# A change to a kernel

A Trainium2 kernel in Tile. Each change is traced through the code before it is run; then its result is given, and at the end why.

## The reference

~~~python
import numpy as np
import jax
import jax.numpy as jnp
def _softmax(x, axis=-1):
    return jax.nn.softmax(x, axis=axis)
def _gelu(x):
    return jax.nn.gelu(x, approximate=True)
def _silu(x):
    return jax.nn.silu(x)
def _sigmoid(x):
    return jax.nn.sigmoid(x)
def _layernorm(x, axis=-1, eps=1e-5):
    m = jnp.mean(x, axis=axis, keepdims=True)
    v = jnp.var(x, axis=axis, keepdims=True)
    return (x - m) / jnp.sqrt(v + eps)
def _scatter_add(tgt, idx, src, axis=0):
    return tgt.at[idx].add(src)
def _segment_sum(src, seg, n):
    return jax.ops.segment_sum(src, seg, n)
kernel_name = 'mk_adj_seq_d1_adj_256_870abe'
def setup_inputs(seed: int = 0):
    np.random.seed(seed)
    _w = jnp.asarray
    def _rec_inputs():
        import jax
        import jax.numpy as jnp
        _gk = jax.random.key(seed)
        x = -9.806e-05 + 1 * jax.random.normal(jax.random.fold_in(_gk, 1), (16, 1024, 256), jnp.float32)
        _a = jax.random.bernoulli(jax.random.fold_in(_gk, 2), 0.00390625, (1024, 1024))
        _a = jnp.logical_or(_a, jnp.swapaxes(_a, -1, -2))
        _a = jnp.logical_or(_a, jnp.eye(1024, dtype=bool))
        _af = _a.astype(jnp.float32)
        _af = _af * jax.random.uniform(jax.random.fold_in(_gk, 3), (1024, 1024), jnp.float32, 0.05, 0.189921)
        adj = _af
        return x, adj
    x, adj = _rec_inputs()
    def _L0_gnn_setup():
        import jax, jax.numpy as jnp
        import numpy as np
        B, C, D = (16, 128, 256)
        key = jax.random.key(seed)
        ks = jax.random.split(key, 12)
        s = 0.05
        return {'h_t': jax.random.normal(ks[0], (B, C, D), jnp.float32), 'A_a': jax.random.normal(ks[1], (C, C), jnp.float32) * s, 'A_m': jax.random.normal(ks[2], (C, C), jnp.float32) * s, 'W1': jax.random.normal(ks[3], (2 * D, D), jnp.float32) * s, 'b1': jax.random.normal(ks[4], (D,), jnp.float32) * s, 'W2': jax.random.normal(ks[5], (D, 1), jnp.float32) * s, 'b2': jax.random.normal(ks[6], (1,), jnp.float32) * s, 'Wa': jax.random.normal(ks[7], (D, D), jnp.float32) * s, 'ba': jax.random.normal(ks[8], (D,), jnp.float32) * s, 'Wm': jax.random.normal(ks[9], (D, D), jnp.float32) * s, 'bm': jax.random.normal(ks[10], (D,), jnp.float32) * s, 'beta1': jnp.float32(1.0), 'beta2': jnp.float32(1.0), 'beta3': jnp.float32(1.0)}
    _L0_gnn_all = _L0_gnn_setup()
    _L0_gnn_in = {k: v for k, v in _L0_gnn_all.items() if k in ('W1', 'b1', 'W2', 'b2', 'Wa', 'ba', 'Wm', 'bm', 'beta1', 'beta2', 'beta3', )}
    del _L0_gnn_all
    return {
        "x": x,
        "adj": adj,
        "L0_gnn_W1": _L0_gnn_in["W1"],
        "L0_gnn_b1": _L0_gnn_in["b1"],
        "L0_gnn_W2": _L0_gnn_in["W2"],
        "L0_gnn_b2": _L0_gnn_in["b2"],
        "L0_gnn_Wa": _L0_gnn_in["Wa"],
        "L0_gnn_ba": _L0_gnn_in["ba"],
        "L0_gnn_Wm": _L0_gnn_in["Wm"],
        "L0_gnn_bm": _L0_gnn_in["bm"],
        "L0_gnn_beta1": _L0_gnn_in["beta1"],
        "L0_gnn_beta2": _L0_gnn_in["beta2"],
        "L0_gnn_beta3": _L0_gnn_in["beta3"],
    }
def reference(x, adj, L0_gnn_W1, L0_gnn_b1, L0_gnn_W2, L0_gnn_b2, L0_gnn_Wa, L0_gnn_ba, L0_gnn_Wm, L0_gnn_bm, L0_gnn_beta1, L0_gnn_beta2, L0_gnn_beta3):
    import jax
    import jax.numpy as jnp
    def _L0_gnn_ref(h_t, A_a, A_m, W1, b1, W2, b2, Wa, ba, Wm, bm, beta1, beta2, beta3):
        import jax, jax.numpy as jnp
        import numpy as np
        B, C, D = (16, 128, 256)
        d = h_t.shape[-1]
        pre_u = jnp.einsum('bud,dk->buk', h_t, W1[:d])
        pre_v = jnp.einsum('bvd,dk->bvk', h_t, W1[d:])
        hidden = jax.nn.relu(pre_u[:, :, None, :] + pre_v[:, None, :, :] + b1)
        S = jax.nn.sigmoid(jnp.einsum('buvk,ko->buvo', hidden, W2)[..., 0] + b2[0])
        a_t = jnp.einsum('buv,bud->bvd', S * A_a, h_t)
        m_t = jnp.einsum('uv,bud->bvd', A_m, h_t) * h_t
        z_t = beta1 * h_t + beta2 * (jnp.einsum('bvd,de->bve', a_t, Wa) + ba) + beta3 * (jnp.einsum('bvd,de->bve', m_t, Wm) + bm)
        return z_t
    x = _L0_gnn_ref(x, adj, adj, L0_gnn_W1, L0_gnn_b1, L0_gnn_W2, L0_gnn_b2, L0_gnn_Wa, L0_gnn_ba, L0_gnn_Wm, L0_gnn_bm, L0_gnn_beta1, L0_gnn_beta2, L0_gnn_beta3)
    return x
~~~

## The kernel

This version passes the check below.

~~~python
from contextlib import ExitStack
import concourse.bass as bass
import concourse.tile as tile
from concourse import bass_isa, mybir
from concourse._compat import with_exitstack
FP = mybir.dt.float32
FR = mybir.dt.float32r
I32 = mybir.dt.int32
AF = mybir.ActivationFunctionType
ALU = mybir.AluOpType
AX = mybir.AxisListType
P = 128
@with_exitstack
def kernel_body(
    ctx: ExitStack,
    tc: tile.TileContext,
    x: bass.AP,
    xT: bass.AP,
    adj: bass.AP,
    adjT: bass.AP,
    W1: bass.AP,
    b1: bass.AP,
    W2: bass.AP,
    b2: bass.AP,
    Wa: bass.AP,
    ba: bass.AP,
    Wm: bass.AP,
    bm: bass.AP,
    beta1: bass.AP,
    beta2: bass.AP,
    beta3: bass.AP,
    out: bass.AP,
):
    nc = tc.nc
    B, N, D = x.shape
    NT = N // P
    DC = D // P
    GB = 4
    NG = B // GB
    GD = GB * D
    W = 64
    NW = P // W
    TW = 5
    E = TW * P
    S = 24
    U = W // 2
    Q = 4
    V = W // Q
    QUARTERS = [[0], [0, 1], [1, 2], [2, 3], [3]]
    RC = 5 + S
    BIG = float(N * N)
    assert D == 256 and DC == 2 and NW == 2 and S % 8 == 0 and TW == Q + 1
    const = ctx.enter_context(tc.tile_pool(name="const", bufs=1))
    dram = ctx.enter_context(tc.tile_pool(name="dram", bufs=1, space=bass.MemoryType.DRAM))
    table = [dram.tile([N, 2 * GD], FP, name=f"table{g}") for g in range(NG)]
    adj_flat = adjT.rearrange("v (u one) -> (v u) one", one=1)
    x_rows = x.rearrange("b n d -> n b d")
    xT_rows = xT.rearrange("b (c p) n -> p (b c) n", p=P)
    def load_rows(src, n, name, engine=nc.scalar, at_=None):
        t = const.tile([P, n], FP, name=name) if at_ is None else at_
        engine.dma_start(t, bass.AP(tensor=src.tensor, offset=src.offset, ap=[[0, P], [1, n]]))
        return t
    def load_weights(src, name, engine=nc.scalar):
        t = const.tile([P, DC, D], FP, name=name)
        engine.dma_start(t, src.rearrange("(c p) k -> p c k", p=P))
        return t
    w_u = load_weights(W1[0:D], "w_u")
    def fixed(shape, name, dt=FP):
        return const.tile(shape, dt, name=name)
    ones = fixed([P, 2], "ones")
    nc.vector.memset(ones[:, 0:1], 1.0)
    nc.vector.memset(ones[:, 1:2], -1.0)
    nc.scalar.activation(fixed([P, 2], "gated"), ones, AF.Sigmoid)
    ukey = fixed([P, N], "ukey")
    nc.vector.tensor_tensor_scan(ukey, ones[:, 0:1].to_broadcast([P, N]), ones[:, 1:2].to_broadcast([P, N]),
                                 float(N + 1), ALU.mult, ALU.add)
    upto = fixed([P, E], "upto")
    nc.vector.tensor_scalar(upto, ukey[:, :E], -1.0, float(N), ALU.mult, ALU.add)
    rows32 = fixed([P, 32], "rows32")
    nc.vector.transpose(rows32, upto[:, :32])
    row = rows32[:, 0:1]
    for q in range(1, P // 32):
        sl = slice(32 * q, 32 * q + 32)
        nc.vector.tensor_scalar(row[sl], row[sl], float(32 * q), None, ALU.add)
    late = fixed([P, 1], "late")
    nc.vector.tensor_scalar(late, row, float(W), None, ALU.is_ge)
    soon = fixed([P, 1], "soon")
    nc.vector.tensor_scalar(soon, row, float(W), None, ALU.is_lt)
    MID = TW // 2
    inw = fixed([P, 1], "inw")
    nc.vector.scalar_tensor_tensor(inw, late, -float(W), row, ALU.mult, ALU.add)
    from_q = fixed([P, NW * Q + 1], "from_q")
    nc.vector.tensor_scalar(from_q, upto[:, :NW * Q + 1], float(V), row, ALU.mult, ALU.is_le)
    hv = fixed([P, NW, Q, 1], "hv")
    nc.vector.tensor_tensor(hv.rearrange("p w q one -> p (w q one)"), from_q[:, :-1], from_q[:, 1:], ALU.subtract)
    mine = fixed([P, Q], "mine")
    nc.vector.tensor_tensor(mine, hv[:, 0, :, 0], hv[:, 1, :, 0], ALU.add)
    upper = fixed([P, 1], "upper")
    nc.vector.tensor_scalar(upper, inw, float(U), None, ALU.is_ge)
    since = fixed([P, 1], "since")
    nc.vector.scalar_tensor_tensor(since, upper, 2.0, mine[:, 1:2], ALU.mult, ALU.add)
    nc.vector.tensor_tensor(since, since, mine[:, 3:4], ALU.add)
    nc.vector.tensor_scalar(since, since, float(P), None, ALU.mult)
    until = fixed([P, 1], "until")
    nc.vector.tensor_scalar(until, since, float(2 * P), None, ALU.add)
    base = fixed([P, 1], "base")
    nc.vector.tensor_scalar(base, upper, float(E), None, ALU.mult)
    low_ = fixed([P, 1], "low_")
    nc.vector.tensor_scalar(low_, mine[:, 1:2], float(P), None, ALU.mult)
    second_ = fixed([P, 1], "second_")
    nc.vector.tensor_scalar(second_, mine[:, 2:3], float(P), None, ALU.mult)
    high_ = fixed([P, 1], "high_")
    nc.vector.tensor_scalar(high_, second_, -1.0, float(E), ALU.mult, ALU.add)
    sums = fixed([P, 4, NW, Q, V], "sums")
    ahead = sums[:, 0].rearrange("p w q v -> p (w q) v")
    same = hv.rearrange("p w q one -> p (w q) one").to_broadcast([P, NW * Q, V])
    nc.vector.memset(sums[:, 1:], 0.0)
    nc.vector.tensor_scalar(ahead, upto[:, :P].rearrange("p (q v) -> p q v", v=V), row, None, ALU.is_gt)
    nc.vector.tensor_tensor(ahead, ahead, same, ALU.mult)
    def of(q, n=1):
        return hv[:, :, q:q + n, :].to_broadcast([P, NW, n, V])
    nc.vector.tensor_tensor(sums[:, 0, :, 2:, :], sums[:, 0, :, 2:, :], of(2, 2), ALU.subtract)
    nc.vector.tensor_copy(sums[:, 1, :, 1:2, :], of(0))
    nc.vector.tensor_scalar(sums[:, 1, :, 2:3, :], of(3), -1.0, None, ALU.mult)
    nc.vector.tensor_copy(sums[:, 2, :, 2:3, :], of(1))
    nc.vector.tensor_tensor(sums[:, 3, :, 2:3, :], of(0), of(1), ALU.add)
    slot_of = fixed([P, NW, TW], "slot_of")
    for w in range(NW):
        nc.vector.tensor_scalar(slot_of[:, w, :], upto[:, :TW], float(P), row, ALU.mult, ALU.add)
    ident = fixed([P, P], "ident")
    nc.vector.tensor_scalar(ident, upto[:, :P], row, None, ALU.is_equal)
    place = upto[:, :W].rearrange("p (q v) -> p q v", v=V)
    slot, nth = upto, upto[:, :S]
    unit = fixed([P, P], "unit", FR)
    nc.vector.tensor_scalar(unit, upto[:, :P], 0.0, None, ALU.is_ge)
    edge = fixed([P, 1], "edge")
    nc.vector.tensor_scalar(edge, inw, 0.0, None, ALU.is_equal)
    def spread(parts, v):
        nc.vector.tensor_copy(parts, v)
        nc.vector.tensor_tensor(parts[W:], v[W:], parts[W:].bitcast(FP), ALU.subtract)
        nc.vector.tensor_scalar(parts, parts.bitcast(FP), edge, None, ALU.mult)
    b1_p = fixed([P, D], "b1_p", FR)
    bias_p = fixed([P, D], "bias_p", FR)
    uidx = const.tile([P, NT * NW, TW], I32, name="uidx")
    vidx = const.tile([P, NT * NW, TW], I32, name="vidx")
    val = const.tile([P, NT * NW, TW], FP, name="val")
    onehot = const.tile([P, NT * NW, 2 * Q, V], mybir.dt.bfloat16, name="onehot")
    whose = const.tile([P, NT * NW, E], mybir.dt.uint8, name="whose")
    thr = const.tile([P, NT], FP, name="thr")
    rest = const.tile([P, NT], FP, name="rest")
    nc.gpsimd.memset(val, 0.0)
    turns = const.tile([P, NT + 1], I32, name="turns")
    main = ctx.enter_context(ExitStack())
    gat = main.enter_context(tc.tile_pool(name="gat", bufs=1))
    one = main.enter_context(tc.tile_pool(name="one", bufs=1))
    big = main.enter_context(tc.tile_pool(name="big", bufs=2))
    hts = main.enter_context(tc.tile_pool(name="hts", bufs=NT + 2))
    hta = main.enter_context(tc.tile_pool(name="hta", bufs=2))
    wk = main.enter_context(tc.tile_pool(name="wk", bufs=3))
    lst = ExitStack()
    lists_done = lst.close
    lst = lst.enter_context(tc.tile_pool(name="lst", bufs=1))
    psc = main.enter_context(tc.tile_pool(name="psc", bufs=2, space=bass.MemoryType.PSUM))
    psa = main.enter_context(tc.tile_pool(name="psa", bufs=1, space=bass.MemoryType.PSUM))
    psm = main.enter_context(tc.tile_pool(name="psm", bufs=2, space=bass.MemoryType.PSUM))
    def small(name):
        return psm.tile([P, 512], FP, name="misc")
    def aside(vt):
        return psc.tile([P, GD], FP, name="pc") if vt < EARLY - 1 else small("pl")
    NF = 7
    at_slot, free = {}, list(range(NF))
    EARLY = 4
    fetched = []
    for i in range(NF):
        fetched.append(gat.tile([P, 2 * GD], FP, name=f"fetched{i}"))
    def lists(vt):
        key = fetched[vt + 1][:, :N] if vt < EARLY else lst.tile([P, N], FP, name="key", bufs=1)
        (nc.sync if vt < EARLY else nc.gpsimd).dma_start(key, adjT[vt * P:(vt + 1) * P, :])
        yield "load"
        R = lst.tile([P, RC], FP, name="R", bufs=4)
        top = R[:, 5:5 + S]
        count = lst.tile([P, 1], FP, name="count", bufs=4)
        unread = whose[:, vt * NW:(vt + 1) * NW, :].rearrange("p w e -> p (w e)")[:, :N]
        for c in range(0, N, N if vt < EARLY else N // 2):
            c = slice(c, c + (N if vt < EARLY else N // 2))
            nc.vector.scalar_tensor_tensor(key[:, c], key[:, c], 0.0, ukey[:, c], ALU.not_equal, ALU.mult)
            yield "op"
        yield "slot"
        nc.scalar.activation(unread, key, AF.Sign, accum_out=count)
        yield "cut"
        cand = lst.tile([P, N // P, 8], FP, name="cand", bufs=2)
        for c in range(N // P):
            nc.vector.max(cand[:, c, :], key[:, c * P:(c + 1) * P])
            if c < N // P - 1:
                yield "op"
        yield "cut"
        cut = lst.tile([P, 1], FP, name="cut", bufs=2)
        nc.vector.tensor_reduce(cut, cand[:, :, 7], AX.X, ALU.max)
        yield "op"
        keys = cand.rearrange("p c e -> p (c e)")
        nc.vector.scalar_tensor_tensor(keys, keys, cut, keys, ALU.is_ge, ALU.mult)
        yield "op"
        for s in range(0, S, 8):
            nc.vector.max(top[:, s:s + 8], keys)
            yield "op"
            if s + 8 < S:
                nc.vector.scalar_tensor_tensor(keys, keys, top[:, s + 7:s + 8], keys, ALU.is_lt, ALU.mult)
                yield "op"
        used = lst.tile([P, S], FP, name="used", bufs=4)
        nc.vector.tensor_scalar(used, top, 0.0, None, ALU.is_gt, ALU.add, accum_out=R[:, 0:1])
        yield "op"
        nc.vector.tensor_scalar(R[:, 2:3], row, float(N), float(vt * P * N), ALU.mult, ALU.add)
        yield "op"
        nc.vector.memset(R[:, 3:4], 1.0)
        yield "op"
        nc.vector.tensor_copy(R[:, 4:5], inw)
        yield "step"
        pw = aside(vt)
        for i in range(4):
            nc.tensor.matmul(pw[:, i:i + 1], sums[:, i].rearrange("p w q v -> p (w q v)"), R[:, 0:1],
                             start=True, stop=True)
        yield "wait"
        first = R[:, 1:2]
        from_ = lst.tile([P, 1], FP, name="from", bufs=4)
        nc.vector.tensor_scalar(from_, pw[:, 1:2], base, low_, ALU.add, ALU.max)
        yield "op"
        nc.vector.scalar_tensor_tensor(first, from_, high_, pw[:, 0:1], ALU.min, ALU.add)
        yield "op"
        nc.vector.tensor_scalar(from_, pw[:, 2:3], second_, since, ALU.add, ALU.max)
        yield "op"
        nc.vector.tensor_tensor(from_, pw[:, 3:4], from_, ALU.max)
        yield "op"
        held = lst.tile([P, 1], FP, name="held", bufs=4)
        nc.vector.tensor_scalar(held, first, -1.0, until, ALU.mult, ALU.add)
        yield "op"
        nc.vector.tensor_scalar(held, held, 0.0, R[:, 0:1], ALU.max, ALU.min)
        yield "op"
        nc.vector.scalar_tensor_tensor(held, first, from_, held, ALU.is_ge, ALU.mult)
        yield "op"
        nc.vector.tensor_tensor(R[:, 0:1], held, first, ALU.add)
        yield "op"
        nc.vector.tensor_tensor(rest[:, vt:vt + 1], count, held, ALU.subtract)
        yield "cut"
        mark = lst.tile([P, E], FP, name="made", bufs=1)
        nc.vector.tensor_scalar(mark, slot, R[:, 0:1], None, ALU.is_lt)
        yield "op"
        none = lst.tile([P, 1], FP, name="none", bufs=4)
        nc.vector.tensor_scalar(none, held, 0.0, float(N + 1), ALU.is_equal, ALU.mult)
        yield "op"
        nc.vector.tensor_scalar(held, held, -1.0, None, ALU.add)
        yield "op"
        nc.vector.scalar_tensor_tensor(mark, slot, first, mark, ALU.is_ge, ALU.mult)
        yield "op"
        last = lst.tile([P, 1], FP, name="last", bufs=4)
        nc.vector.scalar_tensor_tensor(used, nth, held, top, ALU.is_equal, ALU.mult, accum_out=last)
        yield "op"
        nc.vector.tensor_tensor(thr[:, vt:vt + 1], last, none, ALU.add)
        yield "op"
        RR = lst.tile([P, NW, RC], FP, name="RR", bufs=2)
        few = lst.tile([P, E], mybir.dt.uint8, name="few", bufs=2)
        yield "slot"
        for w, mine in enumerate((soon, late)):
            nc.vector.tensor_scalar(RR[:, w, :], R, mine, None, ALU.mult)
        yield "step"
        nc.gpsimd.tensor_copy(few, mark)
        for w in range(NW):
            for h in range(2):
                nc.gpsimd.dma_start(whose[h * W:(h + 1) * W, vt * NW + w, :], few[w * W:(w + 1) * W])
        pe = aside(vt)
        for j in range(TW):
            nc.tensor.matmul(pe[:, j * NW * RC:(j + 1) * NW * RC], mark[:, j * P:(j + 1) * P],
                             RR.rearrange("p w r -> p (w r)"), start=True, stop=True)
        M = NW * TW
        L = lst.tile([P, M, RC], FP, name="L", bufs=2)
        nc.scalar.copy(L.rearrange("p (w j) r -> p w j r", w=NW),
                       pe[:, :M * RC].rearrange("p (j w r) -> p w j r", w=NW, r=RC))
        yield "wait"
        s_of = lst.tile([P, M], FP, name="s_of", bufs=2)
        nc.vector.tensor_tensor(s_of, slot_of.rearrange("p w j -> p (w j)"), L[:, :, 1], ALU.subtract)
        yield "op"
        eq = lst.tile([P, M, S], FP, name="eq", bufs=1)
        nc.vector.tensor_tensor(eq, nth.unsqueeze(1).to_broadcast([P, M, S]),
                                s_of.unsqueeze(2).to_broadcast([P, M, S]), ALU.is_equal)
        yield "op"
        nc.vector.tensor_tensor(eq, eq, L[:, :, 5:], ALU.mult)
        yield "op"
        k_of = lst.tile([P, M], FP, name="k_of", bufs=2)
        nc.vector.tensor_reduce(k_of, eq, AX.X, ALU.add)
        yield "op"
        sl = slice(vt * NW, (vt + 1) * NW)
        nc.vector.tensor_scalar(uidx[:, sl].rearrange("p w j -> p (w j)"), k_of, -1.0, float(N), ALU.mult, ALU.add)
        yield "op"
        nc.vector.tensor_tensor(k_of, L[:, :, 2], k_of, ALU.subtract)
        yield "op"
        nc.vector.scalar_tensor_tensor(k_of, L[:, :, 3], -BIG, k_of, ALU.mult, ALU.add)
        yield "op"
        nc.vector.tensor_scalar(vidx[:, sl].rearrange("p w j -> p (w j)"), k_of, BIG + N, None, ALU.add)
        yield "op"
        wanted.extend((i, j) for i in range(vt * NW, (vt + 1) * NW) for j in range(TW))
        yield "cut"
        col = L.rearrange("p (w j) r -> p w j r", w=NW)
        for i in range(2):
            nc.vector.tensor_tensor(
                onehot[:, sl].rearrange("p w (q i) v -> p w q i v", i=2)[:, :, :, i, :],
                place.unsqueeze(1).to_broadcast([P, NW, Q, V]),
                col[:, :, i:i + Q, 4:5].to_broadcast([P, NW, Q, V]), ALU.is_equal)
            if i == 0:
                yield "op"
    wanted = []
    def fetch_val(n):
        for i, j in wanted[:n]:
            nc.gpsimd.indirect_dma_start(
                out=val[:, i, j:j + 1], out_offset=None, in_=adj_flat,
                in_offset=bass.IndirectOffsetOnAxis(ap=vidx[:, i, j:j + 1], axis=0),
                bounds_check=N * N - 1, oob_is_err=False)
        del wanted[:n]
    longest = const.tile([P, NT], FP, name="longest")
    def count_rest():
        most = const.tile([P, 1], FP, name="most")
        nc.vector.tensor_reduce(most, longest, AX.X, ALU.max)
        nc.vector.tensor_copy(turns[:, :NT], longest)
        nc.vector.tensor_copy(turns[:, NT:], most)
    due = {}
    def after(step, f):
        due.setdefault(step, []).append(f)
    FIRST = 6
    order = [(g, vt) for some in (range(FIRST), range(FIRST, NT)) for g in range(2) for vt in some]
    again = [(g, vt) for g, vt in order if vt >= FIRST]
    order += [(g, vt) for g in range(2, NG) for vt in range(NT)]
    hTs = {}
    aside_ = again + [(NG - 1, 0), (NG - 1, 1)]
    def load_hT(k):
        g, nt = k
        hTs[k] = hta.tile([P, GB, DC, P], FP, name="hT_") if k in aside_ else hts.tile([P, GB, DC, P], FP, name="hT")
        nc.sync.dma_start(hTs[k].rearrange("p b c n -> p (b c) n"),
                          xT_rows[:, g * GB * DC:(g + 1) * GB * DC, nt * P:(nt + 1) * P])
    def copy_h(k, engine=nc.scalar):
        g, nt = k
        engine.dma_start(table[g][nt * P:(nt + 1) * P, GD:].rearrange("n (b d) -> n b d", b=GB),
                            x_rows[nt * P:(nt + 1) * P, g * GB:(g + 1) * GB, :])
    def half_product(p, hT, wt, h, begun):
        for bb in range(2):
            for i in range(DC):
                nc.tensor.matmul(p[:, bb * D:(bb + 1) * D], hT[:, 2 * h + bb, i, :], wt[:, i, :],
                                 start=(i == 0 and not begun), stop=(i == DC - 1), skip_group_check=begun)
    def add_row(p, parts):
        nc.tensor.matmul(p, unit, parts.unsqueeze(1).to_broadcast([P, 2, D]),
                         start=True, stop=False, skip_group_check=True)
    def rows(k, tab=None):
        g, nt = k
        for h in range(2):
            step = yield
            c = slice(2 * h * D, (2 * h + 2) * D)
            p = small("p")
            half_product(p, hTs[k], w_u, h, False)
            t = big.tile([P, 2 * D], FP, name=f"tab{h}", bufs=1) if tab is None else tab[:, c]
            nc.scalar.copy(t, p)
            if h == 1 and k in again:
                del hTs[k]
            if tab is None:
                after(step + 1, lambda t=t, c=c: nc.sync.dma_start(table[g][nt * P:(nt + 1) * P, c], t))
        if tab is not None:
            after(step + 1, lambda: nc.sync.dma_start(table[g][nt * P:(nt + 1) * P, :GD], tab))
    cuts = {}
    def halves(k):
        X = cuts[k] = big.tile([P, NW, GD], FR, name="X")
        low = one.tile([P, GD], FP, name="low")
        for h in range(2):
            step = yield
            c = slice(2 * h * D, (2 * h + 2) * D)
            p = small("p")
            add_row(p, b1_p)
            half_product(p, hTs[order[k]], w_v, h, True)
            nc.scalar.copy(X[:, 0, c], p)
            nc.scalar.copy(low[:, c], p)
        after(step + (2 if k else 1), lambda: nc.vector.tensor_tensor(low, low, X[:, 0, :].bitcast(FP), ALU.subtract))
        yield
        nc.scalar.copy(X[W:, 1, :], X[W:, 0, :].bitcast(FP))
        for w in range(NW):
            yield
            nc.scalar.copy(X[(1 - w) * W:(2 - w) * W, w, :], low[w * W:(w + 1) * W])
    engines = mybir.EngineType
    main.enter_context(tc.manual_schedule(
        engines={engines.PE, engines.DVE, engines.Activation, engines.Pool, engines.SP}))
    def do(step):
        for f in due.pop(step, ()):
            f()
    def go(gen, step):
        try:
            gen.send(step)
        except StopIteration:
            pass
    T = TW * NW
    BS = NG * NT
    def where(n):
        k, s = divmod(n, T)
        w, j = divmod(s, TW)
        return k, *order[k], w, j
    def fetch(n):
        k, g, vt, w, j = where(n)
        at_slot[n] = free.pop(0)
        nc.gpsimd.indirect_dma_start(
            out=fetched[at_slot[n]], out_offset=None, in_=table[g],
            in_offset=bass.IndirectOffsetOnAxis(ap=uidx[:, vt * NW + w, j:j + 1], axis=0),
            bounds_check=N - 1, oob_is_err=False)
    def whole(pieces):
        return (said for said in pieces if said not in ("op", "slot"))
    made = [whole(lists(vt)) if vt < EARLY else lists(vt) for vt in range(NT)]
    turn = [(g, vt) for g in range(2) for vt in (*range(FIRST, NT), *range(FIRST))]
    tabs = [fetched[0][:, :GD], fetched[NF - 1][:, :GD], *(f[:, GD:] for f in fetched)]
    for i in range(NT):
        load_hT(turn[i])
        if i in (0, 1, 3, 5):
            next(made[(i + 1) // 2])
    w_v = load_weights(W1[D:2 * D], "w_v", nc.sync)
    spare = hts.tile([P, GB, DC, P], FP, name="hT").rearrange("p b c n -> p b (c n)")
    b1_b = load_rows(b1, D, "b1_b", nc.sync, spare[:, 0])
    w2_b = load_rows(W2, D, "w2_b", nc.sync)
    b2_b = load_rows(b2, 1, "b2_b", nc.sync)
    COPIES = 2
    for i in range(COPIES):
        copy_h(turn[i], nc.sync)
    script = ("r r 0 0", "r r 1 0 0", "r r 1", "r 0 0", "r r 1", "0 2 r 1", "0 0 r r", "1 2 r 1", "v r r 2", "r 1 3",
              "h 2 1 1", "h 2 2 3 u", "2 f 2 2 w h h h", "m 3 w 3 3 3")
    marks, pcs, accs, evs, hbs, LTs, lefts = {}, {}, {}, {}, {}, {}, {}
    def load_mark(q):
        marks[q] = big.tile([P, E], FR, name="mark")
        nc.scalar.copy(marks[q], whose[:, order[q // NW][1] * NW + q % NW, :])
    def warm(times):
        acc = psa.tile([P, 2, D], FP, name="acc0")
        for i in range(times):
            nc.tensor.matmul(acc, unit, b1_p.unsqueeze(1).to_broadcast([P, 2, D]), start=True, stop=True)
    m = 0
    piece = None
    parts = halves(0)
    for t, turns_ in enumerate(script):
        step = t - 100
        do(step)
        for c in turns_.split():
            if c == "r":
                if m % 2 == 0:
                    piece = rows(turn[m // 2], tabs[m // 2] if m // 2 < len(tabs) else None)
                    next(piece)
                go(piece, step)
                if m % 2 == 0 and m // 2 + COPIES < NT:
                    copy_h(turn[m // 2 + COPIES], nc.sync)
                m += 1
            elif c == "h":
                go(parts, step)
            elif c == "v":
                fetch_val(T)
                spread(b1_p, b1_b)
                next(parts)
            elif c == "f":
                for n in range(NF):
                    fetch(n)
            elif c == "u":
                fetch_val(3)
            elif c == "m":
                load_mark(0)
            elif c == "w":
                warm(6)
            else:
                next(made[int(c)], None)
    do(len(script) - 100)
    def scale_late():
        nc.vector.tensor_scalar(ba_b, ba_b, be2, None, ALU.mult)
        nc.vector.scalar_tensor_tensor(bias, bias, be3, ba_b, ALU.mult, ALU.add)
        spread(bias_p, bias)
        nc.vector.tensor_scalar(w_a, w_a, be2, None, ALU.mult)
        nc.vector.tensor_scalar(w_m, w_m, be3, None, ALU.mult)
    def expand(n):
        k, g, vt, w, j = where(n)
        pcs[n] = psc.tile([P, GD], FP, name="pc")
        for h in range(2):
            c = slice(2 * h * D, (2 * h + 2) * D)
            nc.tensor.matmul(pcs[n][:, c], marks[n // TW][:, j * P:(j + 1) * P], cuts[k][:, w, c],
                             start=True, stop=True)
    def left_adj(n):
        k, g, vt, w, j = where(n)
        i = vt * NW + w
        m = len(QUARTERS[j])
        o = max(2 * j - 1, 0)
        lefts[n] = wk.tile([P, 2, 2 * GB - 1, V], FP, name="left", bufs=5)
        nc.scalar.activation(lefts[n][:, :m, 1::GB, :],
                             onehot[:, i, o:o + m, :].unsqueeze(2).to_broadcast([P, m, GB // 2, V]),
                             AF.Copy, scale=val[:, i, j:j + 1])
    running = []
    def piece_of(r, n):
        said = next(r[0], None)
        if said is None:
            running.remove(r)
        else:
            r[1:] = said not in ("slot", "step"), n + {"load": 4, "wait": 2, "slot": 1, "step": 1}.get(said, 0)
    def fill(n, gap=True):
        for r in running:
            if r[1] == gap and r[2] <= n:
                piece_of(r, n)
                break
    def add(n):
        t = fetched[at_slot[n]][:, :GD]
        nc.vector.tensor_tensor(t, t, pcs.pop(n), ALU.add)
    def gate(n):
        m = len(QUARTERS[n % TW])
        t = fetched[at_slot[n]][:, :GD].rearrange("p (b d) -> p b d", b=GB)
        sc = wk.tile([P, GB], FP, name="sc")
        for b in range(GB):
            fill(n)
            nc.vector.scalar_tensor_tensor(t[:, b, :], t[:, b, :], 0.0, w2_b,
                                           ALU.max, ALU.mult, accum_out=sc[:, b:b + 1])
        gt = wk.tile([P, GB], FP, name="gt")
        nc.scalar.activation(gt, sc, AF.Sigmoid, bias=b2_b)
        for b in range(GB):
            nc.scalar.activation(lefts[n][:, :m, 2 * b, :], lefts[n][:, :m, 1 + b // 2 * GB, :],
                                 AF.Copy, scale=gt[:, b:b + 1])
    def aggregate(n):
        k, g, vt, w, j = where(n)
        left, f = lefts.pop(n), fetched[at_slot[n]]
        for i, q in enumerate(QUARTERS[j]):
            h, r = divmod(q, 2)
            first = j == h * MID and r == 0
            if first:
                accs[h] = psa.tile([P, 2, D], FP, name=f"acc{h}")
            for b in range(GB):
                nc.tensor.matmul(accs[h][b * 2 * V:(b + 1) * 2 * V, r, :],
                                 left[:, i, 2 * b - b % 2:2 * b - b % 2 + 2].rearrange("p k v -> p (k v)"), f[:, GD + b * D:GD + (b + 1) * D],
                                 start=first, stop=(j == q + 1), skip_group_check=True)
    def half_end(n, q):
        evs[q] = one.tile([P, 2, D], FP, name=f"ev{q}")
        nc.scalar.copy(evs[q], accs.pop(q))
    def turn_over(k, w, q, step):
        if w == 0 and q == 0:
            LTs[k] = one.tile([P, GB, 2, DC, P], FP, name="LT")
        LT = LTs[k]
        pt = small("pt").rearrange("p (r k c v) -> p r k c v", r=2, c=DC, v=V)
        ev = evs.pop(q)
        for i in range(4):
            r, c = divmod(i, DC)
            nc.tensor.transpose(pt[:, r, :, c, :], ev[:, r, c * P:(c + 1) * P], ident)
        v = slice(w * W + q * U, w * W + (q + 1) * U)
        r = (w * W + q * U) // V
        nc.scalar.copy(LT.rearrange("p b k c (r v) -> p r (b k c) v", v=V)[:, r:r + 2],
                       pt.rearrange("p r k c v -> p r (k c) v"))
        apart = k == BS - 1 and w == NW - 1
        if not apart:
            if not q:
                return
            v = slice(w * W, (w + 1) * W)
        def times_h():
            m = LT.rearrange("p (b two) k c n -> p b (two k c) n", two=2)[:, :, DC:3 * DC, v]
            h = hTs[order[k]].rearrange("p (b two) c n -> p b (two c) n", two=2)[:, :, :, v]
            nc.vector.tensor_tensor(m, m, h, ALU.mult)
            if w == NW - 1 and q == 1:
                del hTs[order[k]]
        after(step + (1 if k == BS - 1 or w else 2), times_h)
    def block_end(k):
        g, vt = order[k]
        hb = hbs[k]
        for h in range(2):
            for i, wt in ((1, w_a), (0, w_m)):
                step = yield
                if i:
                    pz = small("pz")
                    add_row(pz, bias_p)
                for bb in range(2):
                    for c in range(DC):
                        nc.tensor.matmul(pz[:, bb * D:(bb + 1) * D], LTs[k][:, 2 * h + bb, i if bb else 1 - i, c, :], wt[:, c, :],
                                         start=False, stop=(i == 0 and c == DC - 1), skip_group_check=True)
            z = pz.rearrange("p (b d) -> p b d", b=2)
            if step >= ROOM:
                z = LTs[k][:, 2 * h].rearrange("p k c n -> p (k c n)").rearrange("p (b d) -> p b d", b=2)
                nc.scalar.copy(z, pz.rearrange("p (b d) -> p b d", b=2))
            after(step + 1, lambda hb=hb[h], z=z: nc.vector.scalar_tensor_tensor(hb, hb, be1, z, ALU.mult, ALU.add))
            b = g * GB + 2 * h
            after(step + 2, lambda hb=hb[h], b=b: nc.sync.dma_start(
                out[b:b + 2, vt * P:(vt + 1) * P, :].rearrange("b p d -> p b d"), hb))
        del hbs[k], LTs[k]
    tails = [(0, W, 0), (0, W, 1), (W, U, 2), (W + U, U, 3)]
    def tail_rows(t, v, m, f):
        g, vt = order[BS - 1]
        for i in range(P // m):
            b = g * GB + i + (f * P // m if m == W else 0)
            yield hbs[BS - 1][i * m:(i + 1) * m, f, :], t[b, vt * P + v:vt * P + v + m, :]
    def tail(parts, step):
        LT, hb = LTs[BS - 1], hbs[BS - 1]
        v, m, f = parts[0]
        c = P // m
        pz = small("pz")
        n = len(parts) * D
        nc.tensor.matmul(pz[:, :n], unit, bias_p.unsqueeze(1).to_broadcast([P, len(parts), D]),
                         start=True, stop=False, skip_group_check=True)
        for i, wt in enumerate((w_m, w_a)):
            for r in range(len(parts)):
                for d in range(DC):
                    for b in range(c):
                        bb = r * c + b
                        nc.tensor.matmul(pz[b * m:(b + 1) * m, r * D:(r + 1) * D], LT[:, bb, i if bb % 2 else 1 - i, d, v:v + m],
                                         wt[:, d, :], start=False, stop=(i == 1 and d == DC - 1), skip_group_check=True)
            if i == 0:
                step = yield
        def add():
            z = hb[:, f:f + len(parts), :]
            nc.vector.scalar_tensor_tensor(z, z, be1, pz[:, :n].rearrange("p (r d) -> p r d", d=D), ALU.mult, ALU.add)
            for part in parts:
                for i, (z, o) in enumerate(tail_rows(out, *part)):
                    (nc.scalar if i % 2 else nc.sync).dma_start(o, z)
        after(step + 1, add)
    advance = {0: (3,), 2: (3,), 4: (3,)}
    start_list = dict(zip((0, 16, 48, 88), range(EARLY, NT)))
    loads, at = {}, {}
    def plan(blocks, ns):
        for k, (load, *pieces) in zip(blocks, ns):
            loads[load] = k
            at.update((n, k) for n in pieces)
    plan(turn[NT:], ((0, 1, 8), (1, 9, 11), (3, 18, 19), (8, 21, 28), (14, 29, 31), (20, 38, 39), (26, 41, 48),
                     (33, 49, 51)))
    for g, first in ((2, 60), (3, 140)):
        plan([(g, vt) for vt in range(NT)], ((first - 4 + 10 * i, first + 8 + 10 * i, first + 11 + (first + 8 + 10 * i >= 110) + 10 * i)
                                             for i in range(NT)))
    plan(again, ((103,), (113,), (125,), (133,)))
    begun = set(turn[:NT])
    end = parts = piece = last = None
    def made_rows(n):
        nonlocal piece, last
        if n in loads:
            if loads[n] in begun and loads[n][0] == 1:
                aside_.remove(loads[n])
            load_hT(loads[n])
            if loads[n] not in begun:
                copy_h(loads[n])
                begun.add(loads[n])
        if n in at:
            if at[n] != last:
                last = at[n]
                piece = rows(last)
                next(piece)
            go(piece, n)
    def products(n, k, s):
        nonlocal end, parts
        made_rows(n)
        if (s == 2 and 0 < k < BS) or n == total:
            turn_over(k - 1, 1, 1, n)
        z = 3 if n < ROOM else 4
        if z <= s < z + 4 and 0 < k < BS:
            if s == z:
                end = block_end(k - 1)
                next(end)
            go(end, n)
        if ROOM <= n < total - T:
            if s in (8, 9):
                turn_over(k, 0, s - 8, n)
        elif s == 7 and k < BS:
            turn_over(k, 0, 0, n)
        if s == 7 and k == BS - 1 or s == 8 and n < ROOM:
            turn_over(k, 0, 1, n)
        if (s == 0 and 0 < k < BS) or n == total - 1:
            turn_over(k - (s == 0), 1, 0, n)
        if n == total - 2:
            end = tail(tails[:2], n)
            next(end)
        elif n == total - 1:
            go(end, n)
        elif n >= total:
            end = tail([tails[2 + n - total]], n)
            next(end)
            go(end, n)
            go(end, n)
        later = n >= ROOM
        if k + 1 < BS and s - later in (0, 2, 3, 5, 6):
            if s == later:
                parts = halves(k + 1)
                next(parts)
            go(parts, n)
    for n in range(2):
        expand(n)
    left_adj(0)
    total = BS * T
    ROOM, MORE, PAIRS = 110, 1, 110
    ahead = NF
    add(0)
    def refill():
        nonlocal ahead
        while free and ahead < total:
            fetch(ahead)
            ahead += 1
    def gather_in(n):
        aggregate(n)
        free.append(at_slot.pop(n))
        refill()
        fetch_val(1 + (n % 3 == 0))
        if (n + 1) % TW in (0, MID + 1):
            half_end(n, 0 if (n + 1) % TW else 1)
    done = 0
    for n in range(total + 2):
        k, s = divmod(n, T)
        if n < total - 3:
            last_in = n - 1 if n % 2 or n < PAIRS else done
        else:
            last_in = n
        while done < min(last_in, total):
            gather_in(done)
            done += 1
        if n % TW == 1 and n // TW + 1 < total // TW:
            load_mark(n // TW + 1)
        if n < ROOM:
            if n + 2 < total:
                expand(n + 2)
            products(n, k, s)
        if n + 1 < total:
            add(n + 1)
        if n < total:
            gate(n)
            if n + 1 < total:
                left_adj(n + 1)
        do(n)
        if n >= ROOM and n + 2 < total:
            expand(n + 2)
        if n == 1:
            w_a = load_weights(Wa, "w_a", nc.sync)
            w_m = load_weights(Wm, "w_m", nc.sync)
            bias = load_rows(bm, D, "bias", nc.sync, spare[:, 1])
            ba_b = load_rows(ba, D, "ba_b", nc.sync, spare[:, 2])
            be1 = load_rows(beta1, 1, "be1", nc.sync)
            be2 = load_rows(beta2, 1, "be2", nc.sync)
            be3 = load_rows(beta3, 1, "be3", nc.sync)
            after(10, scale_late)
        if s in (5, 7) and k < BS - 1:
            h = s // 7
            hb = big.tile([P, 2, D], FP, name="h_blk", bufs=4)
            hbs.setdefault(k, []).append(hb)
            g, vt = order[k]
            nc.sync.dma_start(hb.rearrange("p b d -> p (b d)"),
                              table[g][vt * P:(vt + 1) * P, GD + 2 * h * D:GD + (2 * h + 2) * D])
        if n == total - 6:
            hbs[BS - 1] = hts.tile([P, GB, DC, P], FP, name="hT").rearrange("p b c n -> p b (c n)")
            for v, m, f in tails:
                for h, o in tail_rows(x, v, m, f):
                    nc.sync.dma_start(h, o)
        for i in advance.get(n, ()):
            next(made[i], None)
        if n in start_list:
            running.append([made[start_list[n]], True, n])
            piece_of(running[-1], n)
        fill(n, False)
        if n >= ROOM:
            products(n, k, s)
        if n == ROOM:
            assert not running and all(next(x, None) is None for x in made)
            lists_done()
            more = main.enter_context(tc.tile_pool(name="more", bufs=1))
            for i in range(MORE):
                free.append(len(fetched))
                fetched.append(more.tile([P, 2 * GD], FP, name=f"fetched{len(fetched)}"))
            refill()
        if n == 120:
            nc.gpsimd.partition_all_reduce(longest, rest, P, bass_isa.ReduceOp.max)
            after(n + 12, count_rest)
    do(total + 2)
    assert not due and not hTs and all(next(x, None) is None for x in made)
    main.close()
    any_left = nc.values_load(turns[0:1, NT:NT + 1], min_val=0, max_val=N,
                              skip_runtime_bounds_check_because="a count of at most N")
    with tc.If(any_left > 0):
        with ExitStack() as s2:
            fb = s2.enter_context(tc.tile_pool(name="fb", bufs=1))
            fw = s2.enter_context(tc.tile_pool(name="fw", bufs=2))
            b1_f = load_rows(b1, D, "fb_b1", nc.sync, fb.tile([P, D], FP, name="fb_b1"))
            fps = s2.enter_context(tc.tile_pool(name="fps", bufs=1, space=bass.MemoryType.PSUM))
            for vt in range(NT):
                hb = fb.tile([P, B, D], FP, name="fb_h")
                nc.sync.dma_start(hb, x_rows[vt * P:(vt + 1) * P, :, :])
                pvb = fb.tile([P, B, D], FP, name="fb_pv")
                for b in range(B):
                    hT = fw.tile([P, DC, P], FP, name="fb_hT")
                    nc.sync.dma_start(hT, xT_rows[:, b * DC:(b + 1) * DC, vt * P:(vt + 1) * P])
                    pp = fps.tile([P, D], FP, name="fb_pp")
                    for c in range(DC):
                        nc.tensor.matmul(pp, hT[:, c, :], w_v[:, c, :], start=(c == 0), stop=(c == DC - 1))
                    nc.vector.tensor_tensor(pvb[:, b, :], pp, b1_f, ALU.add)
                adj_b = fb.tile([P, N], FP, name="fb_adj")
                nc.sync.dma_start(adj_b, adjT[vt * P:(vt + 1) * P, :])
                key = fb.tile([P, N], FP, name="fb_key")
                nc.vector.scalar_tensor_tensor(key, adj_b, 0.0, ukey, ALU.not_equal, ALU.mult)
                nc.vector.scalar_tensor_tensor(key, key, thr[:, vt:vt + 1], key, ALU.is_lt, ALU.mult)
                am = fb.tile([P, 2, B, D], FP, name="fb_am")
                nc.vector.memset(am, 0.0)
                f = fb.tile([P, 2 * GD], FP, name="fb_f")
                nc.vector.memset(f, 0.0)
                n_turns = nc.values_load(turns[0:1, vt:vt + 1], min_val=0, max_val=N,
                                         skip_runtime_bounds_check_because="a count of at most N")
                with tc.For_i(0, n_turns, 1):
                    top = fw.tile([P, 8], FP, name="fb_top")
                    nc.vector.max(top, key)
                    idx = fw.tile([P, 1], I32, name="fb_idx")
                    nc.vector.tensor_scalar(idx, top[:, 0:1], -1.0, float(N), ALU.mult, ALU.add)
                    v1 = fw.tile([P, 1], FP, name="fb_val")
                    pick = fw.tile([P, N], FP, name="fb_pick", bufs=1)
                    nc.vector.scalar_tensor_tensor(pick, ukey, top[:, 0:1], adj_b, ALU.is_equal, ALU.mult,
                                                   accum_out=v1)
                    nc.vector.scalar_tensor_tensor(key, key, top[:, 0:1], key, ALU.is_lt, ALU.mult)
                    for g in range(NG):
                        nc.gpsimd.indirect_dma_start(
                            out=f, out_offset=None, in_=table[g],
                            in_offset=bass.IndirectOffsetOnAxis(ap=idx, axis=0),
                            bounds_check=N - 1, oob_is_err=False)
                        sc = fw.tile([P, GB], FP, name="fb_sc")
                        for b in range(GB):
                            hid = fw.tile([P, D], FP, name="fb_hid")
                            nc.vector.tensor_tensor(hid, f[:, b * D:(b + 1) * D], pvb[:, g * GB + b, :], ALU.add)
                            nc.vector.scalar_tensor_tensor(hid, hid, 0.0, w2_b, ALU.max, ALU.mult,
                                                           accum_out=sc[:, b:b + 1])
                        wt = fw.tile([P, GB], FP, name="fb_wt")
                        nc.scalar.activation(wt, sc, AF.Sigmoid, bias=b2_b)
                        nc.vector.tensor_scalar(wt, wt, v1, None, ALU.mult)
                        for b in range(GB):
                            hu = f[:, GD + b * D:GD + (b + 1) * D]
                            gb = g * GB + b
                            nc.vector.scalar_tensor_tensor(am[:, 0, gb, :], hu, v1, am[:, 0, gb, :],
                                                           ALU.mult, ALU.add)
                            nc.vector.scalar_tensor_tensor(am[:, 1, gb, :], hu, wt[:, b:b + 1], am[:, 1, gb, :],
                                                           ALU.mult, ALU.add)
                nc.vector.tensor_tensor(am[:, 0], am[:, 0], hb, ALU.mult)
                ob = out[:, vt * P:(vt + 1) * P, :].rearrange("b p d -> p b d")
                nc.sync.dma_start(hb, ob)
                for b in range(B):
                    pt = fps.tile([P, 2, DC, P], FP, name="fb_pt")
                    lt = fw.tile([P, 2, DC, P], FP, name="fb_lt")
                    for k in range(2):
                        for c in range(DC):
                            nc.tensor.transpose(pt[:, k, c, :], am[:, k, b, c * P:(c + 1) * P], ident)
                    nc.vector.tensor_copy(lt, pt)
                    pz = fps.tile([P, D], FP, name="fb_pz")
                    for k, w in enumerate((w_m, w_a)):
                        for c in range(DC):
                            nc.tensor.matmul(pz, lt[:, k, c, :], w[:, c, :],
                                             start=(k == 0 and c == 0), stop=(k == 1 and c == DC - 1))
                    nc.vector.tensor_tensor(hb[:, b, :], pz, hb[:, b, :], ALU.add)
                nc.sync.dma_start(ob, hb)
_W = ["W1", "b1", "W2", "b2", "Wa", "ba", "Wm", "bm", "beta1", "beta2", "beta3"]
_OUTS = [((16, 1024, 256), "float32")]
def kernel(**inputs):
    import numpy as _np
    import concourse.bacc as _bacc
    import concourse.tile as _tile
    from concourse import mybir as _mybir
    from concourse.bass_utils import run_bass_kernel_spmd as _run
    nc = _bacc.Bacc("TRN2", target_bir_lowering=False, num_devices=1)
    x, adj = _np.asarray(inputs["x"]), _np.asarray(inputs["adj"])
    laid = {"x": x, "xT": x.transpose(0, 2, 1), "adj": adj, "adjT": adj.T}
    for name in _W:
        a = _np.asarray(inputs["L0_gnn_" + name])
        laid[name] = a if name in ("W1", "Wa", "Wm") else a.reshape(-1)
    arrays, args = {}, []
    for name, a in laid.items():
        a = _np.ascontiguousarray(a)
        arrays[f"in_{name}_dram"] = a
        args.append(nc.dram_tensor(f"in_{name}_dram", a.shape, _mybir.dt.from_np(a.dtype), kind="ExternalInput").ap())
    for i, (shape, dtype) in enumerate(_OUTS):
        dt = _mybir.dt.from_np(_np.dtype(dtype))
        args.append(nc.dram_tensor(f"out_{i}_dram", shape, dt, kind="ExternalOutput").ap())
    with _tile.TileContext(nc) as tc:
        kernel_body(tc, *args)
    r = _run(nc, [arrays], core_ids=[0])
    return r.results[0]["out_0_dram"]
~~~

## The check

Each version is built for the chip and then run in the instruction-level simulator with its race detector on. The run must end, and the outputs must be finite and agree with the reference within bounds. A version can fail by a data race, a semaphore race, a deadlock, NaN or inf, wrong values, a read of memory that it has not written, or a refusal by the build. The simulator fills memory that was never written with NaN and refuses most reads of bytes that still belong to an earlier tile. Tile gives a tile its slot at its first write; tiles of one tag take their slots in the order in which the code first writes them, while other ready work may be reordered; a deadlock over slots is found when the kernel is built.

## Change 1, to the kernel above

~~~diff
--- before.py
+++ after.py
@@ -154,7 +154,7 @@
     gat = main.enter_context(tc.tile_pool(name="gat", bufs=1))
     one = main.enter_context(tc.tile_pool(name="one", bufs=1))
     big = main.enter_context(tc.tile_pool(name="big", bufs=2))
-    hts = main.enter_context(tc.tile_pool(name="hts", bufs=NT + 2))
+    hts = main.enter_context(tc.tile_pool(name="hts", bufs=1))
     hta = main.enter_context(tc.tile_pool(name="hta", bufs=2))
     wk = main.enter_context(tc.tile_pool(name="wk", bufs=3))
     lst = ExitStack()
@@ -167,12 +167,14 @@
         return psm.tile([P, 512], FP, name="misc")
     def aside(vt):
         return psc.tile([P, GD], FP, name="pc") if vt < EARLY - 1 else small("pl")
-    NF = 7
+    NF = 8
     at_slot, free = {}, list(range(NF))
     EARLY = 4
     fetched = []
     for i in range(NF):
         fetched.append(gat.tile([P, 2 * GD], FP, name=f"fetched{i}"))
+    for unset in (fetched[NF - 3][:, :GD], fetched[NF - 2], fetched[NF - 1][:, GD:]):
+        nc.gpsimd.memset(unset, 0.0)
     def lists(vt):
         key = fetched[vt + 1][:, :N] if vt < EARLY else lst.tile([P, N], FP, name="key", bufs=1)
         (nc.sync if vt < EARLY else nc.gpsimd).dma_start(key, adjT[vt * P:(vt + 1) * P, :])
@@ -325,13 +327,25 @@
         due.setdefault(step, []).append(f)
     FIRST = 6
     order = [(g, vt) for some in (range(FIRST), range(FIRST, NT)) for g in range(2) for vt in some]
-    again = [(g, vt) for g, vt in order if vt >= FIRST]
+    again = [(g, vt) for g, vt in order if vt >= FIRST or g == 1]
     order += [(g, vt) for g in range(2, NG) for vt in range(NT)]
     hTs = {}
     aside_ = again + [(NG - 1, 0), (NG - 1, 1)]
+    NH = NT
+    def hT_places(pool, n, first=0):
+        return [pool.tile([P, GB, DC, P], FP, name=f"hT{first + i}") for i in range(n)]
+    hT_free = hT_places(hts, NH)
+    hT_of = {}
+    def drop_hT(k):
+        del hTs[k]
+        if k in hT_of:
+            hT_free.append(hT_of.pop(k))
     def load_hT(k):
         g, nt = k
-        hTs[k] = hta.tile([P, GB, DC, P], FP, name="hT_") if k in aside_ else hts.tile([P, GB, DC, P], FP, name="hT")
+        if k in aside_:
+            hTs[k] = hta.tile([P, GB, DC, P], FP, name="hT_")
+        else:
+            hTs[k] = hT_of[k] = hT_free.pop(0)
         nc.sync.dma_start(hTs[k].rearrange("p b c n -> p (b c) n"),
                           xT_rows[:, g * GB * DC:(g + 1) * GB * DC, nt * P:(nt + 1) * P])
     def copy_h(k, engine=nc.scalar):
@@ -356,7 +370,7 @@
             t = big.tile([P, 2 * D], FP, name=f"tab{h}", bufs=1) if tab is None else tab[:, c]
             nc.scalar.copy(t, p)
             if h == 1 and k in again:
-                del hTs[k]
+                drop_hT(k)
             if tab is None:
                 after(step + 1, lambda t=t, c=c: nc.sync.dma_start(table[g][nt * P:(nt + 1) * P, c], t))
         if tab is not None:
@@ -413,7 +427,8 @@
         if i in (0, 1, 3, 5):
             next(made[(i + 1) // 2])
     w_v = load_weights(W1[D:2 * D], "w_v", nc.sync)
-    spare = hts.tile([P, GB, DC, P], FP, name="hT").rearrange("p b c n -> p b (c n)")
+    spare_ = hT_free.pop(0)
+    spare = spare_.rearrange("p b c n -> p b (c n)")
     b1_b = load_rows(b1, D, "b1_b", nc.sync, spare[:, 0])
     w2_b = load_rows(W2, D, "w2_b", nc.sync)
     b2_b = load_rows(b2, 1, "b2_b", nc.sync)
@@ -469,6 +484,7 @@
         spread(bias_p, bias)
         nc.vector.tensor_scalar(w_a, w_a, be2, None, ALU.mult)
         nc.vector.tensor_scalar(w_m, w_m, be3, None, ALU.mult)
+        hT_free.append(spare_)
     def expand(n):
         k, g, vt, w, j = where(n)
         pcs[n] = psc.tile([P, GD], FP, name="pc")
@@ -551,7 +567,7 @@
             h = hTs[order[k]].rearrange("p (b two) c n -> p b (two c) n", two=2)[:, :, :, v]
             nc.vector.tensor_tensor(m, m, h, ALU.mult)
             if w == NW - 1 and q == 1:
-                del hTs[order[k]]
+                drop_hT(order[k])
         after(step + (1 if k == BS - 1 or w else 2), times_h)
     def block_end(k):
         g, vt = order[k]
@@ -612,12 +628,12 @@
         for k, (load, *pieces) in zip(blocks, ns):
             loads[load] = k
             at.update((n, k) for n in pieces)
-    plan(turn[NT:], ((0, 1, 8), (1, 9, 11), (3, 18, 19), (8, 21, 28), (14, 29, 31), (20, 38, 39), (26, 41, 48),
-                     (33, 49, 51)))
+    plan(turn[NT:], ((0, 1, 8), (1, 9, 12), (9, 18, 19), (13, 22, 28), (20, 29, 32), (29, 38, 39), (33, 42, 48), (40, 49, 51)))
     for g, first in ((2, 60), (3, 140)):
-        plan([(g, vt) for vt in range(NT)], ((first - 4 + 10 * i, first + 8 + 10 * i, first + 11 + (first + 8 + 10 * i >= 110) + 10 * i)
+        plan([(g, vt) for vt in range(NT)], ((first - 4 + 10 * i, first + 8 + 10 * i, first + 12 + 10 * i)
                                              for i in range(NT)))
-    plan(again, ((103,), (113,), (125,), (133,)))
+    plan([(1, vt) for vt in range(FIRST)], [(37 + 10 * i,) for i in range(FIRST)])
+    plan([(g, vt) for g in range(2) for vt in range(FIRST, NT)], ((103,), (113,), (125,), (133,)))
     begun = set(turn[:NT])
     end = parts = piece = last = None
     def made_rows(n):
@@ -675,7 +691,7 @@
         expand(n)
     left_adj(0)
     total = BS * T
-    ROOM, MORE, PAIRS = 110, 1, 110
+    ROOM, MORE, LISTS = 10, 3, 110
     ahead = NF
     add(0)
     def refill():
@@ -694,7 +710,7 @@
     for n in range(total + 2):
         k, s = divmod(n, T)
         if n < total - 3:
-            last_in = n - 1 if n % 2 or n < PAIRS else done
+            last_in = n - 1 if n % 2 or n < ROOM else done
         else:
             last_in = n
         while done < min(last_in, total):
@@ -732,7 +748,7 @@
             nc.sync.dma_start(hb.rearrange("p b d -> p (b d)"),
                               table[g][vt * P:(vt + 1) * P, GD + 2 * h * D:GD + (2 * h + 2) * D])
         if n == total - 6:
-            hbs[BS - 1] = hts.tile([P, GB, DC, P], FP, name="hT").rearrange("p b c n -> p b (c n)")
+            hbs[BS - 1] = hT_free.pop(0).rearrange("p b c n -> p b (c n)")
             for v, m, f in tails:
                 for h, o in tail_rows(x, v, m, f):
                     nc.sync.dma_start(h, o)
@@ -744,14 +760,11 @@
         fill(n, False)
         if n >= ROOM:
             products(n, k, s)
-        if n == ROOM:
+        if n == LISTS:
             assert not running and all(next(x, None) is None for x in made)
             lists_done()
             more = main.enter_context(tc.tile_pool(name="more", bufs=1))
-            for i in range(MORE):
-                free.append(len(fetched))
-                fetched.append(more.tile([P, 2 * GD], FP, name=f"fetched{len(fetched)}"))
-            refill()
+            hT_free.extend(hT_places(more, MORE, NH))
         if n == 120:
             nc.gpsimd.partition_all_reduce(longest, rest, P, bass_isa.ReduceOp.max)
             after(n + 12, count_rest)
~~~

### Trace

1. The hunks in order:
   - `hts` goes from `bufs=NT + 2` to `bufs=1`.
   - `NF` goes from 7 to 8, and three Pool memsets of parts of `fetched` are added.
   - `again` gains the g=1 blocks with vt below `FIRST`. A list `hT_free` of eight named tiles replaces the rotating `hT` tag, with `drop_hT` returning tiles.
   - `rows` and `times_h` call `drop_hT`. `spare` is popped from the list and returned in `scale_late`.
   - The load and piece steps in `plan` move, and g=1 blocks are reloaded at 37, 47, ..., 87.
   - `ROOM` goes from 110 to 10, and the pairing of gathers follows it. The last `hbs` comes from `hT_free`.
   - The closing of `lst` moves to `LISTS`=110, and `more` now holds three hT tiles.

2. Space. One hT tile is 4·2·128·4 = 4096 bytes per partition, one `fetched` is 8192. Before: 7·8192 + 10·4096 = 98304. After: 8·8192 + 8·4096 = 98304. The sum is unchanged. `more` takes 3·4096 = 12288 in the hole left by `lst`. With 32-byte rounding `lst` holds key 4096, made 2560, L 2368, few 1280, eq 960, cand, R and RR 512 each, used 384, and 960 in the small tags, 14144 in all. It fits.

3. Is every byte of `fetched` written before an indirect fetch that skips rows? `tabs` uses `fetched[0][:, :GD]`, `fetched[7][:, :GD]`, then the high halves of 0 to 5 for its first eight entries, all that `turn[:8]` needs. Keys fill the low halves of 1 to 4. What remains is 5 low, 6 whole and 7 high, exactly the three memsets. They are SBUF writes on Pool, which is legal.

4. The prelude. `turn[:8]` is (0,6), (0,7), (0,0)..(0,5). The first two are in `aside_` and use `hta`; the other six take hT0..hT5. `spare_` takes hT6, leaving hT7. `f` now fetches n=0..7, all of block 0, after the sixteenth `r` and its deferred table write. Key 3, in `fetched[4]`, is last read at the second `3` of the script, which stands before `f`.

5. Does `hta`, with two slots, ever need a slot whose last read is later in program order? (1,6) loads at 0, (1,7) at 1. (1,0) at 9 follows the piece at 8. (1,1) at 13 follows 12; (1,2) at 20 follows 19; (1,3) at 29 follows 28; (1,4) at 33 follows 32; (1,5) at 40 follows 39. Later (0,6) at 103, (0,7) at 113, (3,0) at 136 after the drop at 133, and (3,1) at 146 after 143. Every load follows the release.

6. Can `hT_free.pop(0)` meet an empty list? Block k, the last one apart, is dropped by `times_h` in `do(10(k+1)+3)`, before that iteration's `products`. Counts: 1 at start, 2 after 10, 5 after 33; 4 at 37; 5 after 43; 4 at 47; 5 after 53; 3 after 56 and 57; 4 after 63; 2 after 67; 3 after 73; 1 after 77; 2 after 83; 0 after 87; 1 after 93; 0 at 96; 1 after 103; 0 at 106; 3 at 110; 4 after 113; 3 at 116; 4 after 123; 1 after 125, 126 and 133; then one drop before each of 156..206. The pop at 314 has many. The tightest pops, 96 and 106, each follow a drop by three steps.

7. Are reloaded blocks present when used? (1,0) is k=6; `halves(6)` runs at 51 and 53, the load is at 37. (1,5) is k=11: 101 against 87. (1,6) is k=14: 131 against 125. `aside_.remove` finds each g=1 key once, because the first load puts it in `begun` and the second removes it. No key of `loads` or `at` collides. `hTs` ends empty, since every block is dropped once after its final load.

8. Reuse of hT6 by a load after `scale_late`: the loads overwrite `bias` and `ba_b`, last read in `do(10)`; the first pop after that is at 37 and takes hT7. These are repeated writes to one Tile tile, whose access history gives the wait. The tables for g=1: the last piece is at 51, written by `do(52)`; `fetch(60)` follows gather 52, at n=55.

9. The early `ROOM`. Gathers now come in pairs from 10. `evs[0]` for w=0 is written at 10k+5 and popped at s=8, rewritten at 10k+9 and popped at 10k+10; `evs[1]` is written at 10k+7 and popped at s=9, then at 10k+11 and popped at 10k+12. At the crossing, block 0 uses n=7 and 8 for w=0, then 10 and 12. At most four `lefts` are live of five. `add(n+1)` always finds its slot, since eight are in flight.

10. `block_end` now always copies `pz` into `LT[:, 2 * h]`. That quarter is last read by the matmuls just issued, and the other half h=1 reads entries 2 and 3. The sum is read in `do` at s=8 at the latest; in every block but the last that is before the next `LT` is first written in `products` at s=8. Block 0 begins at n=14, after its `times_h` in `do(11)` and `do(13)` and after `scale_late`.

11. The `misc` tag, two PSUM banks, is shared with lists still running. A list's `pw` is written in `fill(m, False)` and read in `gate(m+2)`, so it spans `products(m)` and `products(m+1)`. `pz` spans s=4 to 5 and 6 to 7. Could a third be live then? `halves` writes at s=1 and 3, `turn_over` at 8, 9, 0 and 2, and the new piece steps fall at s=1, 8, 9, 2. None lies inside a `pz` span, and the other users are copied out at once by ScalarE; `pe` likewise. One bank therefore stays available to pass on while `pw` waits, given that slots come from a free pool. List 4's `pw` falls near n=11 and list 5's near 27, so they do not meet.

12. The values and lists. `fetch_val` is delayed by at most one iteration and runs well ahead: about 24 entries by n=9, when entry 10 is needed. `lists` keep their pacing because `fill` is called as before, so the assertion at 110 stands where it stood.

13. Weighing: the riskiest access is the `misc` slot held by `pw` with `products` now after it; the piece steps 12, 22, 32, 42, chosen outside the `pz` spans, close it. The hT list never runs dry, every fetched byte is initialised, and space is even. The forecast is a pass, with a slot deadlock as the residual doubt.

Verdict before the run: it passes the check (chance of passing: 82 in 100).

### Result

The version passed the check. It also gave the right result on a Trainium2 chip.

## Why change 1 passed

A near version produced NaN or inf:

~~~text
NonfiniteError: fetched7_174 has 13824 nan elements, 42.1875%
~~~

From that version to this one:

~~~diff
--- before.py
+++ after.py
@@ -174,4 +174,6 @@
     for i in range(NF):
         fetched.append(gat.tile([P, 2 * GD], FP, name=f"fetched{i}"))
+    for unset in (fetched[NF - 3][:, :GD], fetched[NF - 2], fetched[NF - 1][:, GD:]):
+        nc.gpsimd.memset(unset, 0.0)
     def lists(vt):
         key = fetched[vt + 1][:, :N] if vt < EARLY else lst.tile([P, N], FP, name="key", bufs=1)
~~~

The easiest place to break is the first use of a gather buffer. With `NF = 8` the prelude fetches n=0..7 and n=7 fills `fetched[7]` for the first time. `bounds_check=N - 1, oob_is_err=False` leaves rows with out-of-range indices unwritten. `tabs` gives that buffer's low half rows, but nothing else writes its high half before `aggregate`, which multiplies `f[:, GD + b * D:GD + (b + 1) * D]`.

The added `memset` of `fetched[NF - 1][:, GD:]` closes this. Without it the message counts 13824 NaN elements, 42.1875% of 32768. That is 54 of 128 rows of a 128 by 256 operand, the shape of that matmul slice, so likely this read. A zero weight does not help, since zero times NaN is NaN.

n=7 is j=2, the middle tile, where each window's free places likely lie. That would also explain why slots 5 and 6 (j=0 and 1) were not named; their memsets are not shown to be needed. In the kernel before the change, with `NF = 7`, n=7 reused a buffer already holding finite rows.

The rule comes from the code and the check's NaN fill.

The trace in hindsight. The forecast was right. Step 3 decided it: it lists the unwritten parts and matches them with the three memsets; the near run confirms the high half of `fetched[7]`.

Step 10 is false in "`times_h` in `do(11)` and `do(13)`": `turn_over(0, 0, 1, 8)` with w=0 adds 2, so the first is `do(10)`. The conclusion stands, as block 0's products begin at n=14.

Step 11 is off in "list 5's near 27": `fill` serves list 4 first until it ends at n=22, so list 5's `pw` is written at n=30. List 4's `pw` is read in `gate(13)`, so the two still do not meet.

Step 13 called the `misc` slot the riskiest; the run shows the uninitialised rows as a real failure. The pass settles the doubt over a slot deadlock.

The sums of step 2, the free-tile counts of step 6 and the 24 entries of step 12 recount correctly.

To carry over. When a change adds buffers filled by an indirect fetch that skips out-of-range rows, check for each half of each buffer who writes finite data before the first fetch, since zero weights do not mask NaN.
